# A change to a kernel

A Trainium2 kernel in raw Bass. Each change is traced through the code before it is run; then its result is given, and at the end why.

## The inputs

From the reference program:

~~~python
kernel_name = 'mk_decoder_preln_d2_seqx_r8_209ff1'
~~~

The reference program's inputs, by name, type and shape:

~~~text
x: float32 [64, 128, 128]
ctx_1024: float32 [64, 77, 128]
fside_BxSxS2_0: float32 [64, 128, 77]
mask_BxSxS2_ik1: int32 [64, 128, 77]
L0_attn_w_q: float32 [128, 128]
L0_attn_w_k: float32 [128, 128]
L0_attn_w_v: float32 [128, 128]
L0_attn_w_o: float32 [128, 128]
L0_xattn_wq_k: float32 [128, 128]
L0_xattn_wq_b: float32 [128]
L0_xattn_wk_k: float32 [128, 128]
L0_xattn_wk_b: float32 [128]
L0_xattn_wv_k: float32 [128, 128]
L0_xattn_wv_b: float32 [128]
L0_xattn_wo_k: float32 [128, 128]
L0_xattn_wo_b: float32 [128]
L0_ffn_gate_w: float32 [512, 128]
L0_ffn_up_w: float32 [512, 128]
L0_ffn_down_w: float32 [128, 512]
L0_ffn_s_in: float32 [1]
L0_ffn_s_in_down: float32 [1]
L1_attn_Wk: float32 [128, 128]
L1_attn_bk: float32 [128]
L1_attn_Wq: float32 [128, 128]
L1_attn_bq: float32 [128]
L1_attn_Wv: float32 [128, 128]
L1_attn_bv: float32 [128]
L1_attn_Wp: float32 [128, 128]
L1_attn_bp: float32 [128]
L1_xattn_qkv_w: float32 [384, 128]
L1_xattn_qkv_b: float32 [384]
L1_xattn_sa_out_w: float32 [128, 128]
L1_xattn_sa_out_b: float32 [128]
L1_xattn_in_proj_w: float32 [384, 128]
L1_xattn_in_proj_b: float32 [384]
L1_xattn_mha_out_w: float32 [128, 128]
L1_xattn_mha_out_b: float32 [128]
L1_xattn_lin1_w: float32 [512, 128]
L1_xattn_lin1_b: float32 [512]
L1_xattn_lin2_w: float32 [128, 512]
L1_xattn_lin2_b: float32 [128]
L1_xattn_ln1_g: float32 [128]
L1_xattn_ln1_b: float32 [128]
L1_xattn_ln2_g: float32 [128]
L1_xattn_ln2_b: float32 [128]
L1_xattn_ln3_g: float32 [128]
L1_xattn_ln3_b: float32 [128]
L1_ffn_router_w: float32 [128, 8]
L1_ffn_router_b: float32 [8]
L1_ffn_w_c_fc: float32 [8, 128, 512]
L1_ffn_b_c_fc: float32 [8, 1, 512]
L1_ffn_w_gate: float32 [8, 128, 512]
L1_ffn_b_gate: float32 [8, 1, 512]
L1_ffn_w_c_proj: float32 [8, 512, 128]
L1_ffn_b_c_proj: float32 [8, 1, 128]
~~~

## The kernel

This version passes the check below. Parts that the changes do not touch are left out, as marked.

~~~python
from contextlib import ExitStack, contextmanager
import numpy as np
import concourse.bass as bass
from concourse import mybir
ALU = mybir.AluOpType
ACT = mybir.ActivationFunctionType
F32 = mybir.dt.float32
BF16 = mybir.dt.bfloat16
F16 = mybir.dt.float16
I32 = mybir.dt.int32
U32 = mybir.dt.uint32
AX_X = mybir.AxisListType.X
N_EXPERT = 8
CAPACITY = 38
P = 128
# ... lines 16 to 45 left out
        before, self.nc.sbuf_base = self.nc.sbuf_base, address
# ... lines 47 to 52 left out
class Stage:
    def __init__(self, core, name, place, before):
        self.core, self.name, self.place, self.before = core, name, place, before
# ... lines 56 to 63 left out
    def begin(self, engine):
        for sem in self.from_one:
            engine.sem_inc(sem, 1)
        engine.sem_inc(self.core.opened, 1)
    def enter(self, engine):
        self.before.over(engine)
        engine.wait_ge(self.core.opened, self.place)
# ... lines 71 to 92 left out
    def link(self, engine, ins, n=1):
# ... lines 94 to 104 left out
        ins = dve.scalar_tensor_tensor(out=y, in0=t, scalar=1.5, in1=y, op0=ALU.add, op1=ALU.mult)
        link(ins) if step < 2 else chain.last(dve, ins)
class LayerNorm:
    def __init__(self, stage, prefix):
        core = self.core = stage.core
# ... lines 110 to 116 left out
    def statistics(self, dve, i, source):
# ... lines 118 to 136 left out
    def centre(self, dve, i, s, u, gain, done):
        dve.wait_ge(self.mv_done, i + UNIT * (s + 1))
        for b in range(QUAD):
            ins = dve.scalar_tensor_tensor(out=u[:, b, :], in0=u[:, b, :], scalar=self.mv[s][:, b, 0:1], in1=gain,
# ... lines 141 to 163 left out
def quad_cols(core, q, b=0, n=1):
# ... lines 165 to 191 left out
class QuadNorm:
    def __init__(self, stage, prefix):
        core = self.core = stage.core
# ... lines 195 to 201 left out
    def statistics(self, dve, q, source):
# ... lines 203 to 222 left out
def l0_attention(core, psum, before):
# ... lines 224 to 236 left out
    sem = sems(stage, "xn xnT_ps xnT qk_ps v_ps v_evac qk_evac sq ss qk_n hi lo parts kqT_ps kqT s_ps "
# ... lines 238 to 240 left out
    xnT = [core.sb(f"a0_xnT{s}", [P, QUAD * P]) for s in range(2)]
# ... lines 242 to 259 left out
    K_BANK = (ODD, EVEN, ODD, EVEN)
# ... lines 261 to 267 left out
    def vector(dve):
        def statistics(q):
# ... lines 270 to 273 left out
            ln.statistics(dve, q, lambda b: quad_cols(core, q, b))
        def normalise(q, c):
# ... lines 276 to 325 left out
        def run(after):
            stage.enter(dve)
            def segment(c, h, p, l):
                if l:
                    statistics(l)
                elif h:
                    stage.wait_x(dve, 2)
                    dve.wait_ge(core.opened, 2)
                    after["statistics"](0)
                elif c:
                    after["statistics"](1)
# ... lines 337 to 350 left out
                if l:
                    normalise(l, c)
# ... lines 353 to 367 left out
                elif not c and not h:
# ... lines 369 to 383 left out
            statistics(first)
            blank(dve, 0, sem["zeros"])
            normalise(first, None)
# ... lines 387 to 389 left out
        return dict(run=run)
    def gpsimd(pool):
# ... lines 392 to 405 left out
        def run(after):
            stage.enter(pool)
            def segment(c, h, p, l):
# ... lines 409 to 416 left out
                elif h:
                    pool.wait_ge(core.opened, 2)
                    after["roots"](0)
                elif c:
                    after["roots"](1)
# ... lines 422 to 429 left out
        return dict(run=run)
    def scalar(act):
# ... lines 432 to 442 left out
        def input_copy(q, c):
# ... lines 444 to 446 left out
            act.copy(xnT[q.s][:], psum[:, EVEN, :]).then_inc(sem["xnT"], UNIT)
        def queries_copy(q, k):
            act.wait_ge(sem["qk_ps"], q.at + UNIT // 2 * (k + 1))
            act.wait_ge(sem["qk_n"], q.at)
            act.copy(qk[:, 2 * k:2 * k + 2, :].rearrange("p b c -> p (b c)"),
                     psum[:, EVEN, :]).then_inc(sem["qk_evac"], UNIT // 2)
# ... lines 453 to 459 left out
        def run(after):
            stage.enter(act)
            def segment(c, h, p, l):
                if h:
                    queries_copy(h, 1)
# ... lines 465 to 471 left out
                if p and not c:
                    after["input"]()
                    after["normalise"](1, (0, 1))
# ... lines 475 to 483 left out
                elif h:
                    act.wait_ge(core.opened, 2)
                    after["normalise"](0, (0, 1))
                elif c:
# ... lines 488 to 495 left out
                if l:
                    queries_copy(l, 0)
                elif h:
                    after["normalise"](0, (2, 3))
                elif c:
# ... lines 501 to 507 left out
            queries_copy(first, 0)
            segments(act, N_QUADS, segment)
        return dict(run=run)
    def tensor(pe):
        def turn_input(q):
            pe.wait_ge(sem["xn"], q.at + UNIT)
            for b in range(QUAD):
                ins = pe.transpose(psum[:, EVEN, b * P:(b + 1) * P], xn[q.s][:, b, :], core.ident)
            ins.then_inc(sem["xnT_ps"], UNIT)
        def queries(q, k):
            if k == 0:
                pe.wait_ge(sem["xnT"], q.at + UNIT)
            else:
                pe.wait_ge(sem["qk_evac"], q.at + UNIT // 2)
            for b in (2 * k, 2 * k + 1):
                ins = pe.matmul(psum[:, EVEN, (b % 2) * 2 * C:(b % 2 + 1) * 2 * C], xnT[q.s][:, b * P:(b + 1) * P],
                                core.w["l0_qkT"][:], start=True, stop=True)
            ins.then_inc(sem["qk_ps"], UNIT // 2)
        def values_in(q):
            for b in range(QUAD):
                ins = pe.matmul(psum[:, ODD, b * C:(b + 1) * C], xnT[q.s][:, b * P:(b + 1) * P],
                                core.w["l0_qkvT"][:, 2 * C:3 * C], start=True, stop=True)
            ins.then_inc(sem["v_ps"], UNIT)
        def keys(q, n):
            pe.wait_ge(sem["parts"], q.at + UNIT)
            bank = psum[:, K_BANK[n], :].bitcast(F16)
            for w in range(2):
                for g in range(JH):
                    at = (n * JH + g) * P
                    ins = pe.transpose(bank[:, (w * JH + g) * P:(w * JH + g + 1) * P],
# ... lines 538 to 583 left out
        def run(after):
            stage.enter(pe)
            def segment(c, h, p, l):
# ... lines 587 to 608 left out
                if l:
# ... lines 610 to 613 left out
                    turn_input(l)
                elif c and not h:
                    pe.wait_ge(core.opened, 2)
# ... lines 617 to 627 left out
                if p:
                    if h:
                        pe.wait_ge(sem["v_evac"], h.at + UNIT)
                    elif c:
# ... lines 632 to 637 left out
                elif c and not h:
# ... lines 639 to 656 left out
                if h:
                    if l:
                        pe.wait_ge(sem["qk_evac"], l.at + UNIT)
                    elif c:
# ... lines 661 to 664 left out
                elif c:
                    after["input"]()
            first = Quad(1, 0)
            turn_input(first)
# ... lines 669 to 671 left out
        return dict(run=run)
# ... lines 673 to 722 left out
def prepare(core, psum, inp):
    nc = core.nc
    core.w, core.b = {}, {}
# ... lines 726 to 730 left out
    core.ident, core.turn, core.until = tables["ident"], tables["turn"], tables["until"]
    core.cos_k, core.sin_k, core.cos_q, core.sin_q = (tables[n] for n in ("cos_k", "sin_k", "cos_q", "sin_q"))
    core.slot, core.expert = tables["slot"], tables["expert"]
    core.head_mask = {8: tables["mask8"], 16: tables["mask16"]}
    core.minus_half = core.sb("minus_half", [P, QUAD * 32])
    core.ident16 = core.sb("ident16", [P, P], BF16)
    core.ident_half = core.sb("ident_half", [P, P], F16)
    core.ones16 = core.sb("ones16", [P, P], BF16)
    core.one = core.sb("one", [P, 1])
    core.until16 = core.sb("until16", [P, P], BF16)
    core.ones = core.sb("ones", [P, P])
    core.far = core.sb("far", [P, P // 2], F16)
    core.bo_rows = core.sb("bo_rows", [P, C], BF16)
    core.kbias_cols = core.sb("kbias_cols", [P, 4])
    core.kbias2_cols = core.sb("kbias2_cols", [P, 2])
    core.bvo_rows = core.sb("bvo_rows", [P, C], BF16)
    core.lin1_bias = core.sb("lin1_bias", [P, 4])
    n_blocks = len(TRANSPOSED)
    wT = core.sb("wT", [P, n_blocks * P])
    for name in dict.fromkeys(t[0] for t in TRANSPOSED):
        at = [k for k, t in enumerate(TRANSPOSED) if t[0] == name]
        core.w[name] = wT[:, at[0] * P:(at[-1] + 1) * P]
    for name in DIRECT:
        core.w[name] = core.sb(f"w_{name}", [P, C])
    core.w["router"] = core.sb("w_router", [P, N_EXPERT])
    for name in ("l1a_qJ", "l1a_kJ", "l1a_vp", "x_vo", "x_q"):
        core.w[name] = core.sb(f"w_{name}", [P, C])
# ... lines 758 to 760 left out
        core.b[name] = core.sb(f"b_{name}", [P, n])
    for name in ("l1a_bvp", "x_bvo", "x_plus2", "x_plus3"):
        core.b[name] = core.sb(f"b_{name}", [P, C])
    core.bias_col = core.sb("bias_col", [P, P])
    core.bias_at, at = {}, 0
    for name, _, n in BIAS_ROWS:
        core.bias_at[name] = at
        at += n
    n_rows = at
    core.rot_bias = core.sb("rot_bias", [P, 2])
    core.scaled_bias = core.sb("scaled_bias", [P, 2])
    core.wq16 = core.sb("wq16", [P, 12 * P], BF16)
    core.alpha = core.sb("alpha", [P, 3])
    core.free = nc.sbuf_base
# ... lines 775 to 798 left out
    for k, (_, src, r, c0) in enumerate(TRANSPOSED):
# ... lines 800 to 802 left out
        elif src == "L1_xattn_lin1_w":
# ... lines 804 to 812 left out
    w_loads.append((core.w["router"][:], inp["L1_ffn_router_w"]))
# ... lines 814 to 1012 left out
def l0_cross(core, psum, before, inp, late, early):
# ... lines 1014 to 1021 left out
    sem = sems(stage, "xn xnT_ps xnT q_ps qT ctxT_ps ctxT kT_ps kexp v_ps v neg s_ps max sub exp sum rden gated "
# ... lines 1023 to 1037 left out
    xn, xnT = sb("xn", [P, QUAD, C]), sb("xnT", [P, QUAD * P])
# ... lines 1039 to 1065 left out
    def tensor(pe):
        def turn_input(q):
            pe.wait_ge(sem["xn"], q.at + UNIT)
            pe.wait_ge(sem["kexp"], q.at + UNIT)
            for b in range(QUAD):
                ins = pe.transpose(psum[:, MISC, b * P:(b + 1) * P], xn[:, b, :], core.ident)
            ins.then_inc(sem["xnT_ps"], UNIT)
        def queries(q, p):
            pe.wait_ge(sem["xnT"], q.at + UNIT)
# ... lines 1075 to 1078 left out
            pe.matmul(psum[:, MISC, :], core.w["l0x_q"][:], xnT[:], start=True, stop=True).then_inc(sem["q_ps"], UNIT)
# ... lines 1080 to 1090 left out
        def values_in(q):
            pe.wait_ge(sem["xnT"], q.at + UNIT)
# ... lines 1093 to 1146 left out
        def run(after):
            def segment(c, h, p, l):
# ... lines 1149 to 1190 left out
                if l:
                    turn_input(l)
# ... lines 1193 to 1198 left out
            turn_input(second)
# ... lines 1200 to 1204 left out
        return dict(run=run, context=lead_context, keys=lambda: keys(first), input=lambda: turn_input(first),
                    values=lambda: values_in(first), queries=lambda: queries(first, None))
    def scalar(act):
# ... lines 1208 to 1221 left out
        def input_copy(q, c):
# ... lines 1223 to 1225 left out
            act.copy(xnT[:], psum[:, MISC, :]).then_inc(sem["xnT"], UNIT)
        def queries_copy(q, p):
            act.wait_ge(sem["q_ps"], q.at + UNIT)
            if p:
                act.wait_ge(sem["s_ps"], p.at + UNIT)
            act.activation(qT[q.s][:], psum[:, MISC, :], ACT.Identity, bias=core.scaled_bias[:, 0:1],
                           scale=float(DH) ** -0.5).then_inc(sem["qT"], UNIT)
        def normalise(q, two):
# ... lines 1234 to 1243 left out
        def turned(q, n, chunks, before):
            for j in chunks:
                act.wait_ge(sem["pT_ps"], q.at + UB * n + j + 1)
                if j % 2 == 0 and (n >= 2 or before):
                    act.wait_ge(sem["pv_ps"], q.at + UB * (n - 2) + j + 2)
                act.copy(pT[0:NCTX, n % 2, j, :], psum[0:NCTX, TURN + j % 2, :]).then_inc(sem["pT"], 1)
# ... lines 1250 to 1253 left out
        def run(after):
            def segment(c, h, p, l):
                if p:
                    turned(p, 2, (2, 3), True)
                if h:
                    keys_copy(h, (0, 1), p)
                if p:
                    turned(p, 3, (0, 1), True)
                if h:
                    keys_copy(h, (2, 3), p)
                if p:
                    turned(p, 3, (2, 3), True)
                if h:
                    input_copy(h, c)
                if l:
                    normalise(l, (0, 1))
# ... lines 1270 to 1273 left out
                if c:
                    turned(c, 0, (0, 1), p)
                    exp(c, 2)
                    turned(c, 0, (2, 3), p)
                if h:
                    queries_copy(h, p)
                if c:
                    turned(c, 1, (0, 1), p)
                    exp(c, 3)
                    turned(c, 1, (2, 3), p)
                if l:
                    context_copy(l, h)
                    normalise(l, (2, 3))
                if c:
                    turned(c, 2, (0, 1), p)
                if h:
                    exp(h, 0)
            queries_copy(first, None)
            context_copy(second, first)
            normalise(second, (2, 3))
# ... lines 1294 to 1296 left out
        return dict(run=run, normalise=lambda n, two: normalise(quads[n], two),
                    context=lambda: context_copy(first, None), keys=lambda two: keys_copy(first, two, None),
                    input=lambda: input_copy(first, None))
    def gpsimd(pool):
# ... lines 1301 to 1308 left out
        def weights(q, n):
            pool.wait_ge(sem["gated"], q.at + UB * (n + 1))
            pool.wait_ge(sem["rden"], q.at + UB * (n + 1))
            g = heads(gated[:, n % 2, :])
            pool.tensor_tensor(g, g, bc(rden[:, n % 2, :], 2, NCTX), ALU.mult).then_inc(sem["weighted"], UB)
        def roots(q, before):
            pool.wait_ge(sem["mean"], q.at + UNIT)
            pool.tensor_scalar(ve[q.s][:], mv[q.s][:, :, 1], LN_EPS, None, ALU.add).then_inc(sem["ve"], UNIT)
            pool.tensor_scalar(lower[q.s][:], mv[q.s][:, :, 0], -1.0, None, ALU.mult)
            if before:
                pool.wait_ge(sem["xn"], before.at + UNIT)
            pool.wait_ge(sem["ve"], q.at + UNIT)
            pool.tensor_tensor(rstd[q.s][:], ve[q.s][:], core.minus_half[:, 0:QUAD], ALU.pow).then_inc(sem["rstd"], UNIT)
            pool.wait_ge(sem["rstd"], q.at + UNIT)
            pool.tensor_tensor(shift[q.s][:], lower[q.s][:], rstd[q.s][:], ALU.mult).then_inc(sem["shift"], UNIT)
        def run(after):
            def segment(c, h, p, l):
                if p:
                    weights(p, 0)
                    for n in range(1, QUAD):
                        gates(p, n, True)
                        weights(p, n)
                if l:
                    roots(l, c)
# ... lines 1333 to 1339 left out
        return dict(run=run, roots=lambda n: roots(quads[n], None), blank=blank)
    def vector(dve):
        def statistics(q, c):
# ... lines 1343 to 1388 left out
        def run(after):
            def segment(c, h, p, l):
                if l:
                    statistics(l, c)
# ... lines 1393 to 1430 left out
        return dict(run=run, statistics=lambda n: statistics(quads[n], None), masks=lambda n: masks(quads[n], None),
# ... lines 1432 to 1435 left out
def l0_ffn(core, psum, before, inp):
    nc = core.nc
    FF = 512
# ... lines 1439 to 1470 left out
    GATE_BANK, UP_BANK, TURN_BANK, DOWN_BANK, SMALL_BANK, X_ABS_BANK, ABS_BANK = range(7)
# ... lines 1472 to 1478 left out
    turned = lambda k: psum[:, TURN_BANK, :].bitcast(BF16)[:, k * FF:(k + 1) * FF]
# ... lines 1480 to 1484 left out
    def tensor(pe):
        def turn_input(q):
            pe.wait_ge(sem["xq"], q.at + UNIT)
            for b in range(QUAD):
                ins = pe.transpose(turned(0)[:, b * P:(b + 1) * P], xq[:, b * C:(b + 1) * C], core.ident16[:])
            ins.then_inc(sem["xqT_ps"], UNIT)
# ... lines 1491 to 1498 left out
        def turn_hidden(q, b):
            pe.wait_ge(sem[f"hq{b // 2}"], q.at + UNIT)
            for k in range(NF):
                at = (b % 2) * FF + k * P
                ins = pe.transpose(turned(0)[:, k * P:(k + 1) * P], hq[:, b // 2, at:at + P], core.ident16[:])
# ... lines 1504 to 1510 left out
        def run(after):
            stage.enter(pe)
            def segment(p, c, h, l, m):
# ... lines 1514 to 1538 left out
                if m:
                    if c:
                        pe.wait_ge(sem["hqT"], c.at + UNIT)
                    elif l:
                        pe.wait_ge(sem["xqT"], l.at + UNIT)
                    turn_input(m)
# ... lines 1545 to 1562 left out
        return dict(run=run)
    def scalar(act):
        def normalise(q, k):
# ... lines 1566 to 1577 left out
        def input_copy(q):
# ... lines 1579 to 1581 left out
            act.copy(xqT[:], turned(0)).then_inc(sem["xqT"], UNIT)
# ... lines 1583 to 1590 left out
        def hidden_copy(q, b):
            act.wait_ge(sem[f"hqT_ps{b // 2}"], q.at + UNIT // 2 * (b % 2 + 1))
            act.wait_ge(sem[f"down_ps{(b + 2) % QUAD}"], q.at + (UNIT if b >= 2 else 0))
            act.copy(hqT[:, b % 2, :], turned(0)).then_inc(sem["hqT"], UB)
        def run(after):
            stage.enter(act)
            def segment(p, c, h, l, m):
                if p:
                    hidden_copy(p, 0)
# ... lines 1600 to 1603 left out
                if p:
                    hidden_copy(p, 1)
                if h:
                    gate_silu(h, 2)
                if m:
                    normalise(m, 0)
                if h:
                    gate_silu(h, 3)
                if m:
                    normalise(m, 1)
                if c:
                    hidden_grid(c, 1)
                if p:
                    hidden_copy(p, 2)
                    hidden_copy(p, 3)
# ... lines 1619 to 1624 left out
        return dict(run=run)
    def gpsimd(pool):
        def roots(q):
            pool.wait_ge(sem["mean"], q.at + UNIT)
            pool.tensor_scalar(ve[q.s][:], mv[q.s][:, :, 1], LN_EPS, None, ALU.add).then_inc(sem["ve"], UNIT)
            pool.tensor_scalar(lower[q.s][:], mv[q.s][:, :, 0], -1.0, None, ALU.mult)
            pool.wait_ge(sem["xn"], q.at)
            pool.wait_ge(sem["ve"], q.at + UNIT)
            pool.tensor_tensor(rstd[q.s][:], ve[q.s][:], core.minus_half[:, 0:QUAD], ALU.pow).then_inc(sem["rstd"], UNIT)
            pool.wait_ge(sem["rstd"], q.at + UNIT)
            pool.tensor_tensor(shift[q.s][:], lower[q.s][:], rstd[q.s][:], ALU.mult).then_inc(sem["shift"], UNIT)
# ... lines 1636 to 1661 left out
        def run(after):
            stage.enter(pool)
            def segment(p, c, h, l, m):
# ... lines 1665 to 1670 left out
                if m:
                    roots(m)
# ... lines 1673 to 1685 left out
        return dict(run=run)
    def vector(dve):
        def statistics(q):
# ... lines 1689 to 1765 left out
        def run(after):
            stage.enter(dve)
            def segment(p, c, h, l, m):
                if p:
                    hidden_round(p, 1)
                if m:
                    statistics(m)
# ... lines 1773 to 1803 left out
        return dict(run=run)
# ... lines 1805 to 1807 left out
def l1_attention(core, psum, before):
# ... lines 1809 to 1811 left out
    sem = sems(stage, "stats mean ve rstd shift xn_lo xn_hi xnT_ps xnT z0_ps z1_ps z2_ps z3_ps z0 z1 z2 z3 sin_k sin_q "
# ... lines 1813 to 1818 left out
    xn, xnT = sb("xn", [P, QUAD, C]), pair("xnT", [P, QUAD * P])
# ... lines 1820 to 1829 left out
    def tensor(pe):
        def turn_input(q):
            pe.wait_ge(sem["xn_lo"], q.at + UNIT)
            pe.wait_ge(sem["xn_hi"], q.at + UNIT)
            pe.wait_ge(sem["xnT"], q.at)
            for b in range(QUAD):
                ins = pe.transpose(psum[:, IN_BANK, b * P:(b + 1) * P], xn[:, b, :], core.ident)
            ins.then_inc(sem["xnT_ps"], UNIT)
        def project(q, j):
            if j == 0:
                pe.wait_ge(sem["xnT"], q.at + UNIT)
            pe.wait_ge(sem[f"z{j}"], q.at)
            pe.matmul(psum[:, Z_BANK + j, :], core.w[WEIGHTS[j]][:], xnT[q.s][:], start=True,
                      stop=True).then_inc(sem[f"z{j}_ps"], UNIT)
        def values_in(q):
            pe.wait_ge(sem["vp"], q.at)
            for b in range(QUAD):
                ins = pe.matmul(psum[:, VALUE_BANK, b * C:(b + 1) * C], xnT[q.s][:, b * P:(b + 1) * P],
# ... lines 1848 to 1865 left out
        def run(after):
            stage.enter(pe)
            def segment(p, c, h, l, m):
# ... lines 1869 to 1871 left out
                if l:
                    turn_input(l)
# ... lines 1874 to 1882 left out
        return dict(run=run)
    def scalar(act):
        def turned(q, j, dst, ready, used):
            act.wait_ge(sem[ready], q.at + UNIT)
            act.wait_ge(sem[used], q.at)
            act.activation(dst[:], z_bank(j), ACT.Identity, bias=BIASES[j]).then_inc(sem[f"z{j}"], UNIT)
        def input_copy(q, c):
# ... lines 1890 to 1892 left out
            act.copy(xnT[q.s][:], psum[:, IN_BANK, :]).then_inc(sem["xnT"], UNIT)
# ... lines 1894 to 1909 left out
        def run(after):
            stage.enter(act)
            def segment(p, c, h, l, m):
                if p:
                    softplus(p)
                if h:
                    turned(h, 1, k_turned, "z1_ps", "rot_k")
                if l:
                    input_copy(l, c)
                if h:
                    turned(h, 3, q_turned, "z3_ps", "rot_q")
# ... lines 1921 to 1925 left out
        return dict(run=run)
    def gpsimd(pool):
        def roots(q):
            pool.wait_ge(sem["mean"], q.at + UNIT)
            pool.tensor_scalar(ve[q.s][:], mv[q.s][:, :, 1], LN_EPS, None, ALU.add).then_inc(sem["ve"], UNIT)
            pool.tensor_scalar(lower[q.s][:], mv[q.s][:, :, 0], -1.0, None, ALU.mult)
            pool.wait_ge(sem["xn_lo"], q.at)
            pool.wait_ge(sem["xn_hi"], q.at)
            pool.wait_ge(sem["ve"], q.at + UNIT)
            pool.tensor_tensor(rstd[q.s][:], ve[q.s][:], core.minus_half[:, 0:QUAD], ALU.pow).then_inc(sem["rstd"], UNIT)
            pool.wait_ge(sem["rstd"], q.at + UNIT)
            pool.tensor_tensor(shift[q.s][:], lower[q.s][:], rstd[q.s][:], ALU.mult).then_inc(sem["shift"], UNIT)
# ... lines 1938 to 1949 left out
        def run(after):
            stage.enter(pool)
            def segment(p, c, h, l, m):
                if c:
                    add_bias(c)
                if m:
                    roots(m)
# ... lines 1957 to 1962 left out
        return dict(run=run)
    def vector(dve):
        def statistics(q, h):
# ... lines 1966 to 1999 left out
        def weights(q):
            dve.wait_ge(sem["ln"], q.at + UNIT)
            dve.wait_ge(sem["o_ps"], q.at)
            dve.scalar_tensor_tensor(out=wt[:].rearrange("p b t -> p (b t)"), in0=psum[:, W_BANK, :], scalar=0.0,
                                     in1=ab[:], op0=ALU.max, op1=ALU.add).then_inc(sem["w"], UNIT)
# ... lines 2005 to 2009 left out
        def run(after):
            stage.enter(dve)
            def segment(p, c, h, l, m):
                if m:
                    statistics(m, h)
# ... lines 2015 to 2022 left out
                if p:
                    weights(p)
# ... lines 2025 to 2032 left out
        return dict(run=run)
# ... lines 2034 to 2036 left out
def l1_cross(core, psum, before, inp):
# ... lines 2038 to 2085 left out
    def tensor(pe):
        def turn(q, bank, src, ready, done):
            pe.wait_ge(ready, q.at + UNIT)
            for b in range(QUAD):
                ins = pe.transpose(psum[:, bank, b * P:(b + 1) * P], src[:, b, :], core.ident)
# ... lines 2091 to 2106 left out
        def turn_input(q):
            turn(q, INPUT_BANK, z[0], sem["z0"], sem["tT_ps"])
# ... lines 2109 to 2171 left out
        def run(after):
            stage.enter(pe)
            def segment(c, h, p, l):
                if h:
                    if p:
                        pe.wait_ge(sem["u2"], p.at + UNIT)
                    elif c:
# ... lines 2179 to 2182 left out
                        pe.wait_ge(sem["u3"], p.at)
                        pe.wait_ge(sem["pT"], p.at + UNIT)
                    else:
                        pe.wait_ge(sem["ctxT"], h.at + UNIT)
                    turn_context(l)
                if p:
                    if h:
# ... lines 2190 to 2200 stand in the diff
                    pe.wait_ge(sem["tT"], h.at + UNIT)
                    values_in(h)
                if p:
                    if c:
                        pe.wait_ge(sem["sub"], c.at + UNIT)
                    else:
                        pe.wait_ge(sem["hT"], p.at)
# ... lines 2208 to 2223 left out
                    turn_weights(c, 0, 2)
                    pe.wait_ge(sem["pT"], c.at + 4)
                    turn_weights(c, 0, 3)
                if p:
                    hidden(p, 2)
                    hidden(p, 3)
                if h:
# ... lines 2231 to 2237 stand in the diff
                if c:
                    if h:
                        pe.wait_ge(sem["v"], h.at + UNIT)
                    else:
                        pe.wait_ge(sem["yT"], p.at + UNIT)
                    values(c, 0, 0)
                    values(c, 0, 1)
                    values(c, 0, 2)
                    values(c, 0, 3)
                    pe.wait_ge(sem["pT"], c.at + 6)
                    turn_weights(c, 1, 0)
                    pe.wait_ge(sem["pT"], c.at + 8)
                    turn_weights(c, 1, 1)
                if h:
# ... lines 2252 to 2258 stand in the diff
                    pe.wait_ge(sem["pT"], c.at + 12)
                    turn_weights(c, 1, 3)
                if h:
                    if p:
                        pe.wait_ge(sem["hT"], p.at + UNIT)
                    elif c:
# ... lines 2265 to 2273 left out
                        pe.wait_ge(sem["pT"], c.at + 14)
                    else:
                        pe.wait_ge(sem["kexp"], h.at + UNIT)
                    keys(l)
                if c:
                    if h:
# ... lines 2280 to 2286 stand in the diff
                if h:
                    pe.wait_ge(sem["sub"], h.at + 8)
                    scores(h, 1)
                if p:
                    if c:
                        pe.wait_ge(sem["pT"], c.at + UNIT)
# ... lines 2293 to 2297 left out
                if l:
# ... lines 2299 to 2302 left out
                    turn_input(l)
# ... lines 2304 to 2312 left out
            turn_input(first)
            segments(pe, N_QUADS, segment)
        return dict(run=run)
    def scalar(act):
        def evacuate(q, dst, bank, ready, used, done):
            act.wait_ge(ready, q.at + UNIT)
            act.wait_ge(used, q.at)
            act.copy(dst[:], psum[:, bank, :]).then_inc(done, UNIT)
# ... lines 2321 to 2334 left out
        def first_copy(q):
            evacuate(q, zT[1], FIRST_BANK, sem["z1T_ps"], sem["q_ps"], sem["z1T"])
        def queries_copy(q, before):
            act.wait_ge(sem["q_ps"], q.at + UNIT)
            if before:
                act.wait_ge(sem["s_ps"], before.at + UNIT)
            act.activation(qT[q.s][:], psum[:, QUERY_BANK, :], ACT.Identity, bias=core.scaled_bias[:, 1:2],
                           scale=float(DH) ** -0.5).then_inc(sem["qT"], UNIT)
        def normalise(q, k, half, source):
# ... lines 2344 to 2352 left out
        def normalise_input(q, half):
            normalise(q, 0, half, lambda b: quad_cols(core, q, b))
        def normalise_first(q, half):
            normalise(q, 1, half, lambda b: psum[:, SELF_BANK, b * C:(b + 1) * C])
        def normalise_second(q, half):
            normalise(q, 2, half, lambda b: u2[:, b, :])
# ... lines 2359 to 2361 left out
        def turned(q, n, c):
            act.wait_ge(sem["pT_ps"], q.at + UU * n + UC * (c + 1))
            act.wait_ge(sem["pv_ps"], q.at)
            act.copy(pT[0:NCTX, n, c, :], psum[0:NCTX, TURN_BANKS[c % 2], :]).then_inc(sem["pT"], UC)
# ... lines 2366 to 2369 left out
        def hidden_copy(q, k):
            act.wait_ge(sem["l1_ps"], q.at + UNIT // NF * (k + 1))
            act.wait_ge(sem["u3_ps"], q.at)
            act.activation(hT[:, k, :], psum[:, S_BANK + k, :], ACT.Relu,
                           bias=lin1_b[:, k:k + 1]).then_inc(sem["hT"], UNIT // NF)
        def run(after):
            stage.enter(act)
            def segment(c, h, p, l):
                if p:
                    turned(p, 1, 3)
# ... lines 2380 to 2388 left out
                    input_copy(h)
                if p:
                    normalise_second(p, 0)
                    normalise_second(p, 1)
                    second_copy(p)
                if c:
# ... lines 2395 to 2433 stand in the diff
            context_copy(first)
            segments(act, N_QUADS, segment)
        return dict(run=run)
    def gpsimd(pool):
        def roots(q, k):
            pool.wait_ge(sem[f"mean{k}"], q.at + UNIT)
            pool.tensor_scalar(ve[k][q.s][:], mv[k][q.s][:, :, 1], LN_EPS, None, ALU.add).then_inc(sem[f"ve{k}"], UNIT)
            if k < 3:
                pool.tensor_scalar(lower[k][q.s][:], mv[k][q.s][:, :, 0], -1.0, None, ALU.mult)
            pool.wait_ge(sem[f"z{k}"], q.at)
            pool.wait_ge(sem[f"ve{k}"], q.at + UNIT)
            pool.tensor_tensor(rstd[k][q.s][:], ve[k][q.s][:], core.minus_half[:, 0:QUAD],
                               ALU.pow).then_inc(sem[f"rstd{k}"], UNIT)
            if k < 3:
                pool.wait_ge(sem[f"rstd{k}"], q.at + UNIT)
                pool.tensor_tensor(shift[k][q.s][:], lower[k][q.s][:], rstd[k][q.s][:], ALU.mult).then_inc(sem[f"shift{k}"], UNIT)
# ... lines 2450 to 2462 left out
        def weights(q, n):
            pool.wait_ge(sem["rden"], q.at + UU * (n + 1))
            s = heads(score[:, n, :])
            pool.tensor_tensor(s, s, bc(rden[:, n, :], 2, NCTX), ALU.mult).then_inc(sem["weighted"], UU)
        def gain(q):
            pool.wait_ge(sem["z3"], q.at + UNIT)
            pool.wait_ge(sem["x_out"], q.at)
            pool.tensor_tensor(w3[:], z[3][:], bc(core.b["ln3_g"][:], 1, QUAD), ALU.mult).then_inc(sem["gained"], UNIT)
# ... lines 2471 to 2474 left out
        def run(after):
            stage.enter(pool)
            def segment(c, h, p, l):
                if l:
                    roots(l, 0)
                if h:
                    first_residual(h, p)
                if c:
                    roots(c, 2)
                    add_bias(c)
                if h:
# ... lines 2486 to 2501 stand in the diff
            roots(first, 0)
            roots(first, 1)
            pool.memset(v[1][:], 0.0).then_inc(sem["blank"], 1)
            segments(pool, N_QUADS, segment)
        return dict(run=run)
    def vector(dve):
        def statistics(q, k, source):
# ... lines 2509 to 2516 left out
        def input_statistics(q):
            statistics(q, 0, lambda b: quad_cols(core, q, b))
        def first_statistics(q):
            dve.wait_ge(sem["u1_ps"], q.at + UNIT)
            statistics(q, 1, lambda b: psum[:, SELF_BANK, b * C:(b + 1) * C])
# ... lines 2522 to 2526 left out
        def second_statistics(q):
            dve.wait_ge(sem["u2"], q.at + UNIT)
            statistics(q, 2, lambda b: u2[:, b, :])
# ... lines 2530 to 2533 left out
        def third_statistics(q):
            dve.wait_ge(sem["u3"], q.at + UNIT)
            statistics(q, 3, lambda b: u3[:, b, :])
# ... lines 2537 to 2574 left out
        def run(after):
            stage.enter(dve)
            def segment(c, h, p, l):
# ... lines 2578 to 2587 left out
                if c and not h:
                    after["keys"]()
                    after["slots"](0)
                    after["slots"](1)
                elif not c and not h:
                    after["slots"](4)
                if h:
                    denominators(h, 0)
                    maximum(h, 1)
                    reciprocals(h, 0)
                if p:
                    third_sum(p)
                if h:
# ... lines 2601 to 2610 stand in the diff
                    denominators(h, 1)
# ... lines 2612 to 2633 stand in the diff
            input_statistics(first)
            first_statistics(first)
            values_copy(first, None)
            dve.wait_ge(sem["blank"], 2)
            segments(dve, N_QUADS, segment)
            dve.wait_ge(sem["x_out"], 1 + UNIT * N_QUADS)
        return dict(run=run)
# ... lines 2641 to 2643 left out
def moe(core, psum, before, inp, out, early, late):
    nc = core.nc
    E, K, F = N_EXPERT, CAPACITY, 512
    NF = F // P
    SLOTS = E * K
# ... lines 2649 to 2651 left out
    N = PER_ITER
    stage = Stage(core, "m", 6, before)
    sem = sems(stage, "xn xnT_ps xnT logit_ps logit top idx oh diff eexp prob count_ps used pos key "
# ... lines 2655 to 2660 left out
    xnT = core.sb("m_xnT", [P, N * P])
    logit = core.sb("m_logit", [P, N, E])
# ... lines 2663 to 2665 left out
    oh = core.sb("m_oh", [P, 2, N, E], BF16)
    prod = core.sb("m_prod", [P, 2, N, E])
# ... lines 2668 to 2675 left out
    xt = core.sb("m_xt", [P, E, N, K])
# ... lines 2677 to 2684 left out
    oT = o_all[:, 0:N * SLOTS].rearrange("p (b e s) -> p b e s", b=N, e=E)
# ... lines 2686 to 2689 left out
    STEPS = E * NF
# ... lines 2691 to 2696 left out
        sp.wait_ge(sem["stored"], 16 * (core.n_batch // PER_ITER))
    def tensor(pe):
        def turn_input(i, s):
            if s == 1:
                pe.wait_ge(sem["xnT"], i + UNIT)
            for b in range(QUAD):
                n = s * QUAD + b
# ... lines 2704 to 2713 stand in the diff
            pe.wait_ge(sem["oh"], i + STEP)
            pe.wait_ge(sem["logit"], i + STEP)
            flat = [oh[:, k, :, :].rearrange("p b e -> p (b e)") for k in range(2)]
            pe.matmul(psum[:, bank, 0:N * E], core.until16[:], flat[0], start=True, stop=True)
            pe.matmul(psum[:, bank, N * E:2 * N * E], core.ones16[:], flat[0], start=True, stop=False)
            pe.matmul(psum[:, bank, N * E:2 * N * E], core.until16[:], flat[1], start=False,
                      stop=True).then_inc(sem["count_ps"], STEP)
        def dispatch(i, n, bank=2):
            pe.wait_ge(sem["disp"], i + BATCH * (n + 1))
            pe.wait_ge(sem["h"] if n < 2 else sem["xt"], i + (0 if n < 2 else BATCH * (n - 1)))
            pe.matmul(psum[:, bank + n % 2, 0:SLOTS], xn[:, n, :], disp[:, n % 2, :], start=True,
                      stop=True).then_inc(sem["xt_ps"], BATCH)
        def iteration(i, ahead):
# ... lines 2727 to 2754 left out
            for k in range(STEPS + LAG):
# ... lines 2756 to 2761 left out
                if ahead and k in (9, 13):
                    pe.wait_ge(sem["x_out"], i)
                    turn_input(i + STEP, (k - 9) // NF)
                if ahead and k == 17:
                    router(i + STEP)
                if ahead and k == 26:
                    places(i + STEP)
# ... lines 2769 to 2799 left out
            with pe.Fori(1, core.loop_end - STEP, STEP) as i:
                iteration(i, True)
            iteration(core.loop_end - 1, False)
        def lead_dispatch(n):
            if n == 0:
                pe.wait_ge(sem["used"], 1 + STEP)
# ... lines 2806 to 2812 stand in the diff
            act.wait_ge(sem["xnT_ps"], i + UNIT * (s + 1))
            act.copy(xnT[:, s * QUAD * P:(s + 1) * QUAD * P], psum[:, 1, :]).then_inc(sem["xnT"], UNIT)
        def chosen_exp(i):
            act.wait_ge(sem["diff"], i + STEP)
            act.activation(ex[:], diff[:], ACT.Exp).then_inc(sem["eexp"], STEP)
        def slots_copy(i, n, bank=2):
            act.wait_ge(sem["xt_ps"], i + BATCH * (n + 1))
            act.copy(xt[:, :, n, :], psum[:, bank + n % 2, 0:SLOTS].rearrange("p (e s) -> p e s", e=E)
                     ).then_inc(sem["xt"], BATCH)
        def iteration(i, ahead):
# ... lines 2823 to 2852 left out
            expert_out(E - 1)
# ... lines 2854 to 2876 left out
        return dict(run=run, input=lambda s: input_copy(1, s), slots=lambda n: slots_copy(1, n, 0))
    def gpsimd(pool):
# ... lines 2879 to 2883 left out
                for s in range(STREAMS):
                    ln.rsqrt(pool, i, s)
        return dict(run=run, roots=lambda s: ln.rsqrt(pool, 1, s))
    def vector(dve):
        link = lambda ins: chain.link(dve, ins)
        def statistics(i, s):
# ... lines 2890 to 2899 stand in the diff
            for n in range(N):
                ins = dve.max(top[:, n, :], logit[:, n, :])
            ins.then_inc(sem["top"], STEP)
            dve.wait_ge(sem["top"], i + STEP)
            dve.tensor_tensor(diff[:], top[:, :, 1], top[:, :, 0], ALU.subtract).then_inc(sem["diff"], STEP)
        def choose(i):
            for n in range(N):
                ins = dve.max_index(idx[:, n, :], top[:, n, :], logit[:, n, :])
# ... lines 2908 to 2910 left out
            for k in range(2):
                ins = dve.tensor_tensor(oh[:, k, :, :], bc(idxf[:, k, :], 2, E), bc(core.expert, 1, N), ALU.is_equal)
# ... lines 2913 to 2919 left out
        def finish(i, bank=1):
            dve.wait_ge(sem["count_ps"], i + STEP)
            dve.wait_ge(sem["oh"], i + STEP)
            dve.tensor_tensor(prod[:].rearrange("p k b e -> p (k b e)"), psum[:, bank, 0:2 * N * E],
# ... lines 2924 to 2928 left out
        def keys(i):
            link(dve.tensor_scalar(over[:], pos[:], float(K), -4.0 * P * E, ALU.is_ge, ALU.mult))
# ... lines 2931 to 2934 left out
        def slots(i, n):
# ... lines 2936 to 2942 left out
        def iteration(i, ahead):
# ... lines 2944 to 2953 left out
            for k in range(STEPS):
# ... lines 2955 to 2967 left out
                if ahead and k in (2, 3):
                    statistics(i + STEP, k - 2)
                if ahead and k in (5, 6):
                    normalise(i + STEP, k - 5)
                if ahead and k == 21:
                    best(i + STEP)
# ... lines 2974 to 2979 left out
            for s in range(STREAMS):
                if ahead:
                    for n in ((0, 1, 2, 3, 4, 5), (6, 7))[s]:
                        slots(i + STEP, n)
                dve.wait_ge(sem["y_ps"], i + UNIT * (s + 1))
                x = core.x_cols(i, s, 0, QUAD)
                dve.tensor_tensor(x, x, psum[:, 1, :], ALU.add).then_inc(sem["x_out"], UNIT)
        def run(after):
            stage.enter(dve)
            with dve.Fori(1, core.loop_end - STEP, STEP) as i:
# ... lines 2990 to 2996 stand in the diff
            keys(1)
        return dict(run=run, statistics=lambda s: statistics(1, s), normalise=lambda s: normalise(1, s),
                    choose=lead_choose, keys=lead_keys, slots=lambda n: slots(1, n))
    stage.sync, stage.tensor, stage.scalar, stage.gpsimd, stage.vector = sync, tensor, scalar, gpsimd, vector
    return stage
def decoder(nc, inp, out, n_batch, const_place):
    with ExitStack() as ctx:
        core = Core(nc, ctx, n_batch)
        core.const_place = const_place
        psum = ctx.enter_context(nc.psum_tensor("psum", [P, 8, 512], F32))
        core.x = core.sb("x_resident", [P, n_batch * C])
        core.x_first = nc.alloc_semaphore("x_first")
        core.x_in = nc.alloc_semaphore("x_in")
        core.experts_in = nc.alloc_semaphore("experts_in")
        core.entered = nc.alloc_semaphore("entered")
        core.opened = nc.alloc_semaphore("opened")
# ... lines 3013 to 3018 left out
        core.w_fc = core.sb("w_fc", [P, N_EXPERT, 4 * P])
        core.w_gate = core.sb("w_gate", [P, N_EXPERT, 4 * P])
        core.w_proj = core.sb("w_proj", [P, N_EXPERT, 4, C])
# ... lines 3022 to 3083 left out
~~~

## The check

Each version is built for the chip and then run in the instruction-level simulator with its race detector on. The run must end, and the outputs must be finite and agree with the reference within bounds. A version can fail by a data race, a semaphore race, a deadlock, NaN or inf, wrong values, a read of memory that it has not written, or a refusal by the build. The simulator fills memory that was never written with NaN and refuses most reads of bytes that still belong to an earlier tile.

## Change 1, to the kernel above

~~~diff
--- before.py
+++ after.py
@@ -2190,11 +2190,10 @@
                         pe.wait_ge(sem["kexp"], h.at + UNIT)
                     else:
                         pe.wait_ge(sem["pT"], p.at + 14)
+                    if not c and not h:
+                        after["logits_read"]()
                     turn_second(p)
-                if c and not h:
-                    pe.wait_ge(core.opened, 6)
-                    after["input"](0)
-                elif p and not c:
+                if p and not c:
                     after["dispatch"](0)
                     after["dispatch"](1)
                 if h:
@@ -2231,7 +2230,8 @@
                     pe.wait_ge(sem["z1"], h.at + UNIT)
                     turn_first(h)
                 elif c:
-                    after["input"](1)
+                    pe.wait_ge(core.opened, 6)
+                    after["input"](0)
                 else:
                     after["dispatch"](2)
                     after["dispatch"](3)
@@ -2252,7 +2252,7 @@
                     pe.wait_ge(sem["z1T"], h.at + UNIT)
                     queries(h)
                 elif c:
-                    after["router"]()
+                    after["input"](1)
                 if c:
                     pe.wait_ge(sem["pT"], c.at + 10)
                     turn_weights(c, 1, 2)
@@ -2280,7 +2280,7 @@
                         pe.wait_ge(sem["qT"], h.at + UNIT)
                     else:
                         pe.wait_ge(sem["u2"], p.at + UNIT)
-                        after["logits_read"]()
+                        after["router"]()
                     project(c)
                     if not h:
                         after["places"]()
@@ -2395,39 +2395,39 @@
                     exp(c, 1)
                 if l:
                     context_copy(l)
-                elif c and not h:
+                elif not c and not h:
+                    after["slots"](0)
+                    after["slots"](1)
+                if p:
+                    hidden_copy(p, 0)
+                if c:
+                    turned(c, 0, 0)
+                    turned(c, 0, 1)
+                if h:
+                    normalise_first(h, 0)
+                if c:
+                    turned(c, 0, 2)
+                if h:
+                    normalise_first(h, 1)
+                if p:
+                    hidden_copy(p, 1)
+                if c:
+                    turned(c, 0, 3)
+                if h:
+                    first_copy(h)
+                if p:
+                    hidden_copy(p, 2)
+                    hidden_copy(p, 3)
+                if c and not h:
                     act.wait_ge(core.opened, 6)
                     after["input"](0)
-                elif not c:
-                    after["slots"](0)
-                    after["slots"](1)
-                if p:
-                    hidden_copy(p, 0)
-                if c:
-                    turned(c, 0, 0)
-                    turned(c, 0, 1)
-                if h:
-                    normalise_first(h, 0)
-                if c:
-                    turned(c, 0, 2)
-                if h:
-                    normalise_first(h, 1)
-                if p:
-                    hidden_copy(p, 1)
-                if c:
-                    turned(c, 0, 3)
-                if h:
-                    first_copy(h)
+                if c:
+                    turned(c, 1, 0)
+                    turned(c, 1, 1)
+                if h:
+                    queries_copy(h, p)
                 elif c:
                     after["input"](1)
-                if p:
-                    hidden_copy(p, 2)
-                    hidden_copy(p, 3)
-                if c:
-                    turned(c, 1, 0)
-                    turned(c, 1, 1)
-                if h:
-                    queries_copy(h, p)
                 if c:
                     turned(c, 1, 2)
             first = Quad(1, 0)
@@ -2486,16 +2486,16 @@
                     weights(h, 0)
                 if l:
                     roots(l, 1)
-                elif h:
+                if p:
+                    roots(p, 3)
+                if h:
+                    weights(h, 1)
+                if p:
+                    gain(p)
+                if p and h and not l:
                     pool.wait_ge(core.opened, 6)
                     after["roots"](0)
                     after["roots"](1)
-                if p:
-                    roots(p, 3)
-                if h:
-                    weights(h, 1)
-                if p:
-                    gain(p)
                 if c:
                     second_residual(c)
             first = Quad(1, 0)
@@ -2601,10 +2601,6 @@
                     subtract(h, 1, c)
                 if l:
                     first_statistics(l)
-                elif h:
-                    dve.wait_ge(core.opened, 6)
-                    after["statistics"](0)
-                    after["statistics"](1)
                 if p:
                     third_statistics(p)
                 if h:
@@ -2612,22 +2608,26 @@
                     reciprocals(h, 1)
                 if l:
                     values_copy(l, c)
-                elif h:
-                    after["normalise"](0)
-                    after["normalise"](1)
-                elif c:
+                elif c and not h:
                     after["slots"](2)
-                else:
+                elif not c:
                     after["slots"](5)
                     after["slots"](6)
                 if p:
                     normalise_third(p, 0)
                     normalise_third(p, 1)
-                    if c and not h:
+                    if h and not l:
+                        dve.wait_ge(core.opened, 6)
+                        after["statistics"](0)
+                        after["statistics"](1)
+                    elif c and not h:
                         after["slots"](3)
                     elif not c:
                         after["slots"](7)
                     residual(p)
+                    if h and not l:
+                        after["normalise"](0)
+                        after["normalise"](1)
             dve.memset(v[0][:], 0.0).then_inc(sem["blank"], 1)
             dve.wait_ge(sem["blank"], 1)
             first = Quad(1, 0)
@@ -2704,10 +2704,10 @@
                 pe.wait_ge(sem["xn"], i + BATCH * (n + 1))
                 ins = pe.transpose(psum[:, 1, b * P:(b + 1) * P], xn[:, n, :], core.ident)
             ins.then_inc(sem["xnT_ps"], UNIT)
-        def router(i):
+        def router(i, bank=1):
             pe.wait_ge(sem["xnT"], i + STEP)
             for n in range(N):
-                ins = pe.matmul(psum[:, 1, n * E:(n + 1) * E], xnT[:, n * P:(n + 1) * P], core.w["router"][:],
+                ins = pe.matmul(psum[:, bank, n * E:(n + 1) * E], xnT[:, n * P:(n + 1) * P], core.w["router"][:],
                                 start=True, stop=True)
             ins.then_inc(sem["logit_ps"], STEP)
         def places(i, bank=1):
@@ -2806,7 +2806,7 @@
             if n == 1:
                 before.last(pe, "u2")
             dispatch(1, n, 0)
-        return dict(run=run, input=lambda s: turn_input(1, s), router=lambda: router(1), places=lambda: places(1, 0),
+        return dict(run=run, input=lambda s: turn_input(1, s), router=lambda: router(1, 2), places=lambda: places(1, 0),
                     logits_read=lambda: pe.wait_ge(sem["logit"], 1 + STEP), dispatch=lead_dispatch)
     def scalar(act):
         def input_copy(i, s):
@@ -2890,10 +2890,10 @@
             ln.statistics_of(dve, i, s, lambda b: core.x_cols(i, s, b))
         def normalise(i, s):
             ln.apply(dve, i, s, lambda b: core.x_cols(i, s, b), lambda b: xn[:, s * QUAD + b, :], sem["xn"])
-        def best(i):
+        def best(i, bank=1):
             chain.start(i)
             dve.wait_ge(sem["logit_ps"], i + STEP)
-            dve.tensor_tensor(logit[:], psum[:, 1, 0:N * E].rearrange("p (b e) -> p b e", b=N),
+            dve.tensor_tensor(logit[:], psum[:, bank, 0:N * E].rearrange("p (b e) -> p b e", b=N),
                               bc(core.b["router_b"][:], 1, N), ALU.add).then_inc(sem["logit"], STEP)
             dve.wait_ge(sem["logit"], i + STEP)
             dve.memset(ln.spare[:], 0.0)
@@ -2990,7 +2990,7 @@
                 iteration(i, True)
             iteration(core.loop_end - 1, False)
         def lead_choose():
-            best(1)
+            best(1, 2)
             choose(1)
         def lead_keys():
             finish(1, 0)
~~~

### Trace

1. Hunks in diff order.
- PE, `turn_second(p)`: `logits_read` is added before it when neither c nor h is live. The early `opened >= 6` wait and `input(0)` leave this spot.
- PE, the `turn_first` place: `input(1)` becomes the `opened` wait plus `input(0)` (PSUM bank 1).
- PE, the `queries` place: `router` becomes `input(1)` (bank 1).
- PE, before `project(c)`: `logits_read` becomes `router`.
- ACT: `input(0)` moves after `hidden_copy(p, 3)`, and `input(1)` moves after `turned(c, 1, 1)`.
- Pool: the MoE `roots` move after `gain(p)`.
- DVE: `statistics` moves after `normalise_third(p)`, and `normalise` after `residual(p)`. The slot branches are reworded.
- `router` and `best` take a bank, which is 2 in the lead.

2. Tail segments. The pipeline runs l, h, c, p. Call the tail segments A (h, c, p), B (c, p) and C (p).
In DVE the old `elif h` after `if l` meant A, and the new `h and not l` inside `if p` is also A, provided p exists there. With N quads numbered from zero, p in A is quad N-3. The old order read MoE statistics of the first two quads before `residual(p)` in A, so its correctness needs N-3 >= 2. Hence p exists. For the slots, `elif c and not h` and `elif not c` select B and C as before. An opening segment has l and never reaches them. Each lead call is still issued once.

3. Does DVE with Pool lock up in A? Pool order is `roots(p, 3)`, `weights(h, 1)`, `gain(p)`, `opened >= 6`, MoE roots, `second_residual(c)`.
DVE order is `reciprocals(h, 1)`, `normalise_third(p)`, MoE statistics, `residual(p)`, MoE normalise. `normalise_third` needs rstd3, which Pool issues before any MoE wait. `weights(h, 1)` needs `rden`, which DVE issues before `normalise_third`. `gain` waits on `z3`, which `normalise_third` supplies. `residual` needs gained rows, and `gain` stands before the MoE roots. The MoE roots need the statistics, which stand before `residual`. Every wait points to something earlier, so there is no cycle among the printed calls. `second_residual(c)` followed the MoE roots before as well; its full body is left out.

4. Is x stale at the new statistics? The read of the first two quads is now later on DVE than before, and `residual(p)` writes quad N-3, which is at least quad 2. The columns are disjoint. The `opened >= 6` wait travels with the statistics, and `normalise` follows on the same queue.

5. PE against ACT in B, with UNIT steps and pT counts of 2 per `turned`.
PE: `hidden(p, 2)`, `hidden(p, 3)`, `opened`, `input(0)`, `values(c, 0, ..)`, wait pT +6, weights (1,0), wait pT +8, weights (1,1), `input(1)`, wait pT +10, weights (1,2), wait pT +12, weights (1,3), later `router`.
ACT: `turned(c, 0, 0..3)` gives pT +8. Then come `hidden_copy(p, 2)` and `(p, 3)`, `input(0)`, `turned(1, 0)` giving +10, `turned(1, 1)` giving +12, `input(1)` and `turned(1, 2)`.
ACT's `hidden_copy(p, 3)` precedes its `input(0)` and needs `l1_ps` from PE's `hidden(p, 3)`, which precedes PE's `input(0)`. PE's `input(1)` waits `xnT >= 1 + UNIT`, which ACT's first copy meets. PE's wait for +10 needs `turned(1, 0)`, which depends on weights (1,0). No cycle appears.

6. Is bank 1 overwritten while ACT reads it? `input(1)` writes the bank after `pe.wait_ge(sem["xnT"], i + UNIT)`, so the first copy has completed. `router` waits `xnT >= 1 + STEP`, where STEP covers both streams, before `project(c)` can be issued. The old code held bank 1 from early B until `project(c)`, across the same values and weight turns. The new hold is a sub-interval of that one, so no bank-1 user printed between them is newly crossed. The removed `logits_read` is replaced for this bank by the `xnT` wait.

7. Are the logits in bank 2 overwritten before `best` reads them? `best(1, 2)` and `router(1, 2)` agree on the bank. After `router` comes `project(c)`, then `places`, which contains `pe.wait_ge(sem["logit"], i + STEP)`. Any later PE write is therefore behind the read, even without the `logits_read` in C. Only `project(c)` runs unguarded. Its bank is in left-out lines. The old code put `logits_read` directly before `project(c)` while logits were in bank 1, which suits a projection into bank 1 but does not prove it.

8. Is bank 2 free when `router` writes it? `turned(p, 1, 3)` runs at the head of C. If `TURN_BANKS[1]` were 2, that read would have to be finished before `router`. Those constants are left out. If bank 2 is a hidden or second-turn bank, ACT's `second_copy(p)` and all `hidden_copy(p, ..)` precede its two input copies. ScalarE is strict FIFO by the Trainium skill's TensorE page, and `xnT >= 1 + STEP` is the completion increment of the later copy, so those reads are finished. The new `logits_read` immediately before `turn_second(p)` points to bank 2 belonging to that turn.

9. Does DVE's `choose` block PE before `router`? `keys` in B requires `choose` ahead of it, in left-out lines. What PE newly needs before `router` includes pT +10 and +12, from ACT alone, and `u2` of p. That `u2` already fed ACT's `normalise_second(p)`, needed for `hidden(p, ..)`, which PE issued earlier. No new wait returns to DVE after `choose`. `places` then supplies `count_ps` for `keys`, as before.

10. Operands: fp32 matmul output of 8 x 8 = 64 columns starts at the head of bank 2 and fits one bank. `best` reads one PSUM tensor with an SBUF bias, which is legal. Each matmul there has `start=True` and none accumulates, so clearing the bank's bits does no harm. Nothing is newly allocated.

11. Weighing: no fault follows from the printed lines. The riskiest new access is `router`'s write of bank 2 with the read by `best`. The `logit` wait in `places` closes it at the back. The unseen bank constants leave a residual risk of a race or wrong values. The forecast is a pass.

Verdict before the run: it passes the check (chance of passing: 77 in 100).

### Result

The version passed the check. It also gave the right result on a Trainium2 chip.

## Why change 1 passed

A near version deadlocked:

~~~text
DeadlockException: Deadlock detected!
simulate(): machine quiescent with 5 timeline(s) still parked — deadlock:
  Core 0: DVE waits for ACT, ACT waits for PE, PE waits for DVE.
  The program has branches, so an instruction said to be still to come may never run.
  Core 0: DVE is stuck at I-8391 (EventSemaphore, just before kernel.py:2565): x1_exp (Sem164) is 249 and must be >= 257. ACT I-11307 (Activation, kernel.py:2360) would add 8, but comes 3 instructions after I-11304, where ACT is stuck.
[cut]
~~~

From that version to this one:

~~~diff
--- before.py
+++ after.py
@@ -2191,4 +2191,5 @@
                     else:
                         pe.wait_ge(sem["pT"], p.at + 14)
+                    if not c and not h:
                         after["logits_read"]()
                     turn_second(p)
~~~

The easiest place to break is the moved `after["logits_read"]()`. It is a PE wait for `logit >= 1 + STEP`. The DVE's `best(1, 2)` raises `logit` only after `dve.wait_ge(sem["logit_ps"], i + STEP)`, and PE's `router` raises `logit_ps`. `router` now stands just before `project(c)` in the segment with c and p but no h, later in that segment than `turn_second(p)`. The line `if not c and not h:` delays the wait to the p-only segment, after `router` and `places`.

The near version lacks that guard, so it also waits in the c, p segment. PE then blocks before both `turn_second(p)` and the `router` it depends on. ACT likely stands in `second_copy(p)`, waiting for that turn, with `exp(c, 1)` queued behind it. The message fits: the ACT Activation that would add 8 comes 3 instructions after the stuck one, and DVE sees `x1_exp` at 249 where 257 is needed. PE waiting for DVE is likely the `logit` wait. The printed part of the message does not name PE's semaphore.

The rule comes from the code: each engine's stream is in order, so a wait may not stand ahead of the same engine's instruction that its producer needs. In this version `places` has already waited for `logit`, so the guarded wait adds no cycle.

The trace in hindsight. Step 1 recorded the guard "when neither c nor h is live", and step 7 found the `logit` wait in `places`. Together these decide that the p-only wait can be met. The gap is in step 5: its c, p order starts at `hidden(p, 2)`, and no step asks what the guard excludes, an earlier wait in that segment ahead of `router`. The pT counts +8, +10 and +12 recount correctly. Steps 7 and 8 rested on left-out bank constants, and step 8 guessed the bank of `turn_second`. Step 9 assumed where `choose` stands. The simulator pass settles these doubts for the checker's run. The chip run shows only a right result there.

To carry over. When a change moves a producer such as `router` later in a pipelined segment, list every segment in which each wait on its result runs, and check that none stands before the producer on the same engine.
